# A change to a kernel

A Trainium2 kernel in raw Bass. Each change is traced through the code before it is run; then its result is given, and at the end why.

## The inputs

From the reference program:

~~~python
kernel_name = 'mk_decoder_postln_d1_seqx_r4_bb1e98'
~~~

The reference program's inputs, by name, type and shape:

~~~text
x: float32 [4, 1024, 256]
ctx_1024: float32 [4, 77, 256]
L0_attn_Wq: float32 [256, 256]
L0_attn_bq: float32 [256]
L0_attn_Wk: float32 [256, 256]
L0_attn_bk: float32 [256]
L0_attn_Wv: float32 [256, 256]
L0_attn_bv: float32 [256]
L0_attn_Wo: float32 [256, 256]
L0_attn_bo: float32 [256]
L0_attn_layerscale: float32 [256]
L0_xattn_wq_w: float32 [256, 256]
L0_xattn_wq_b: float32 [256]
L0_xattn_wk_w: float32 [256, 256]
L0_xattn_wk_b: float32 [256]
L0_xattn_wv_w: float32 [256, 256]
L0_xattn_wv_b: float32 [256]
L0_xattn_dense_w: float32 [256, 256]
L0_xattn_dense_b: float32 [256]
L0_ffn_W_r: float32 [256, 256]
L0_ffn_W_k: float32 [256, 256]
L0_ffn_W_v: float32 [256, 256]
L0_ffn_mu_r: float32 [256]
L0_ffn_mu_k: float32 [256]
~~~

## The kernel

This version passes the check below. Parts that the changes do not touch are left out, as marked.

~~~python
from contextlib import ExitStack
import numpy as np
import concourse.bass as bass
from concourse import mybir
F32 = mybir.dt.float32
F32R = mybir.dt.float32r
ALU = mybir.AluOpType
ACT = mybir.ActivationFunctionType
AX = mybir.AxisListType.X
P = 128
B, S, D = 4, 1024, 256
KC = D // P
NT = B * S // P
TB = S // P
NG = NT // 4
NJ = NT // 2
NS = NG * TB
H, DH = 16, 16
SC = 77
HC = H // KC
SP = SC + 1
FO = SP // 2
WP = HC * SP
RV = -(-WP // P)
PW = KC * WP
PPAD = WP + RV * P
EPS = 1e-5
BANK = 512
NX = 3
NXR = 2
NA = 4
NAR = 3
NY = 3
NP = 4
PIECES = ((0, 5), (5, 11), (11, H))
NARROW = 256
WIDE = 5 * SC + 1
MIDDLE = 6 * SC
WK = WIDE + NARROW
KEYS = ((0, 0, 5, 0), (0, 5, 8, WIDE), (1, 8, 11, NARROW - 3 * SC), (1, 11, H, NARROW))
PRODUCTS = (((0, 0, WIDE, 0),),
# ... lines 42 to 44 left out
    def __init__(self, sem, per=1):
        self.sem, self.per = sem, per
    def at(self, i, k=None):
        return self.sem, self.per * i + (self.per if k is None else k)
# ... lines 49 to 51 left out
    def wait_ge(self, sem, value):
        if value > self.seen.get(sem.name, 0):
            self.seen[sem.name] = value
            self.eng.wait_ge(sem, value)
def decoder_layer(nc, io):
    ctx = ExitStack()
    with ctx:
        def done(name, per=1):
            return Done(ctx.enter_context(nc.semaphore("s_" + name)), per)
        def tensor(stack, name, shape, dt=F32):
            return stack.enter_context(nc.sbuf_tensor(name, shape, dt))
        def halves(stack, name, shape):
            return tensor(stack, name + "_hi", shape, F32R), tensor(stack, name + "_lo", shape, F32R)
        big = ctx.enter_context(nc.psum_tensor("big", [P, 3 * BANK], F32))
        ring = ctx.enter_context(nc.psum_tensor("ring", [P, 5, BANK], F32))
# ... lines 67 to 73 left out
        x_bank = ring[:, 2, :]
        xd_bank = ring[:, 3, :]
        pv_bank = ring[:, 4, :]
        ty_bank, fr_bank, fk_bank = (big[:, n * BANK:(n + 1) * BANK] for n in range(3))
        fv_bank = [ring[:, 0, :], ring[:, 1, :]]
        xs = tensor(ctx, "xs", [P, NT, D])
        ident = tensor(ctx, "ident", [P, P])
        consts = tensor(ctx, "consts", [P, 12])
# ... lines 82 to 84 left out
        eps4, half4, minus4 = (consts[:, 4 * n:4 * n + 4] for n in range(3))
        st1, mv1, rs1 = tensor(ctx, "st1", [P, 4, 2, 6]), tensor(ctx, "mv1", [P, 4, 2, 2]), tensor(ctx, "rs1", [P, 4, 2])
        stl, mvl, rsl = tensor(ctx, "stl", [P, 4, 6]), tensor(ctx, "mvl", [P, 4, 2]), tensor(ctx, "rsl", [P, 4])
        st2, mv2, rs2 = tensor(ctx, "st2", [P, 2, 2, 6]), tensor(ctx, "mv2", [P, 2, 2, 2]), tensor(ctx, "rs2", [P, 2, 2])
        nb2 = tensor(ctx, "nb2", [P, 2, 2])
        nb3 = tensor(ctx, "nb3", [P, 2, 2])
        st3, mv3, rs3 = tensor(ctx, "st3", [P, 2, 2, 6]), tensor(ctx, "mv3", [P, 2, 2, 2]), tensor(ctx, "rs3", [P, 2, 2])
        with ExitStack() as ph:
            qkT0, vv0 = halves(ph, "qkT0", [P, 4, S]), halves(ph, "vv0", [P, TB, D])
# ... lines 94 to 137 left out
        with ExitStack() as ph:
            wf_raw = tensor(ph, "wf_raw", [P, 3, KC, D])
            w_f = halves(ph, "wf", [P, 3, KC, D])
            mu = tensor(ph, "mu", [P, 2, KC])
            x2T = tensor(ph, "x2T", [P, 2, KC, 2 * P + 1])
            dd = tensor(ph, "dd", [P, 2, KC, 2 * P])
            xm = tensor(ph, "xm", [P, 2, 2, KC, 2 * P])
            xmT = halves(ph, "xmT", [P, 2, 2, KC, 2 * P])
            gate = tensor(ph, "gate", [P, 3, 2 * D])
            kr = tensor(ph, "kr", [P, 2, BANK])
            kk = tensor(ph, "kk", [P, 2, BANK])
            kkT = halves(ph, "kkT", [P, 2, BANK])
            y = tensor(ph, "y", [P, NY, 2, D])
        consts_pool = done("consts_pool")
# ... lines 152 to 169 left out
        xq_pe, xq_act, xq_dve = done("xq_pe"), done("xq_act", 2), done("xq_dve", 2)
        xs_pe, mx_dve, ex_act = done("xs_pe"), done("mx_dve"), done("ex_act")
        fo_pool, sum_dve, rc_dve, pn_pool = done("fo_pool"), done("sum_dve"), done("rc_dve"), done("pn_pool")
        tp_pe, tp_act, tp_dve = done("tp_pe"), done("tp_act"), done("tp_dve")
        pv_pe, pv_act, pv_dve = done("pv_pe"), done("pv_act"), done("pv_dve")
        pw_pe, pw_act, pw_dve = done("pw_pe"), done("pw_act"), done("pw_dve")
        xd_pe, xda_dve, xds_dve, xds_pool, ln2_act, ln2_dve = (
            done("xd_pe"), done("xda_dve"), done("xds_dve", 4), done("xds_pool", 4), done("ln2_act"), done("ln2_dve"))
        wf_dve = done("wf_dve", 2)
        ty_pe, ty_act, ty_pool, xm_dve = done("ty_pe"), done("ty_act"), done("ty_pool", 2), done("xm_dve", 4)
        xmh_act, xml_pool = done("xmh_act"), done("xml_pool")
        fr_pe, fr_act, fk_pe, kr_act, kk_act, kkl_dve = (
            done("fr_pe"), done("fr_act"), done("fk_pe"), done("kr_act"), done("kk_act", 2), done("kkl_dve"))
        fv_pe, fva_dve, fvb_dve, fvs_dve, fvs_pool = (
            done("fv_pe"), done("fva_dve"), done("fvb_dve"), done("fvs_dve", 4), done("fvs_pool", 2))
        ln3_dve, ln3_act = done("ln3_dve"), done("ln3_act", 2)
        out_dma = [done(f"out_dma{n}", 16) for n in range(NY)]
        LOAD_W, LOAD_B, LOAD1, LOAD2, LOAD3 = 2, 2, 5, 12, 5
        XQW, XDW, XKW, XVW = range(4)
        MIX_R, MIX_K, VW = range(3)
        def split_product(pe, out, stationary, moving, first=True, last=True, check=True):
            n = len(stationary)
            for k in range(n):
                (sh, sl), (mh, ml) = stationary[k], moving[k]
                for q, (s_, m_) in enumerate(((sh, mh), (sh, ml), (sl, mh))):
                    mm = pe.matmul(out, s_, m_, start=first and k == 0 and q == 0,
                                   stop=last and k == n - 1 and q == 2, skip_group_check=not check)
            return mm
        def hi_lo(pair, *at):
            return tuple(t[(slice(None),) + at] for t in pair)
        def f(ap):
            return ap.bitcast(F32)
        def bc(name, n=D):
            return io[name].rearrange("(o n) -> o n", o=1).to_broadcast([P, n])
        def rows(name):
            return io[name].rearrange("(k p) n -> p k n", p=P)
        def tiles(ap, n=2):
            return ap.rearrange("p (t d) -> p t d", t=n)
# ... lines 208 to 224 left out
        with nc.Block() as block:
            @block.sync
            def _(sp):
                w = Once(sp)
                def load_xt(i):
                    if i >= NXR:
                        w.wait_ge(*xt_pool.at(i - NXR))
                    sp.dma_start(xraw[:, i % NXR], xT_dram[:, :, i * 2 * P:(i + 1) * 2 * P])\
                        .then_inc(xt_dma[i % NXR].sem, 16)
                def load_rows(g):
                    sp.dma_start(xs[:, 4 * g:4 * g + 4, :], x_dram[:, 4 * g:4 * g + 4, :]).then_inc(load_x[g].sem, 16)
                load_xt(0)
                sp.dma_start(wraw[:, :, D:2 * D], rows("wkT")).then_inc(load_w.sem, 16)
                sp.dma_start(bqk[:, 0:D], bc("bq")).then_inc(load_b.sem, 16)
                sp.dma_start(bqk[:, D:2 * D], bc("bk")).then_inc(load_b.sem, 16)
                load_xt(1)
                sp.dma_start(wv_raw[:], rows("wv")).then_inc(load1.sem, 16)
                sp.dma_start(wo_ls[:], rows("woT")).then_inc(load1.sem, 16)
                sp.dma_start(ls[:], bc("ls")).then_inc(load1.sem, 16)
                sp.dma_start(bvcol[:], io["bv"]).then_inc(load1.sem, 16)
                sp.dma_start(bo[:], bc("bo")).then_inc(load1.sem, 16)
                sp.dma_start(ident[:], io["ident"]).then_inc(load_id.sem, 16)
                for i in range(2, NJ):
                    load_xt(i)
                    if i >= 4 and i % 2 == 0:
                        load_rows((i - 4) // 2)
                load_rows(NG - 2)
                load_rows(NG - 1)
                for buffer, name in ((bqcol, "xbq"), (bkcol, "xbk")):
                    sp.dma_start(buffer[:], io[name]).then_inc(load2.sem, 16)
                sp.dma_start(bxv[:], bc("xbv")).then_inc(load2.sem, 16)
                sp.dma_start(bxd[:], bc("xbd")).then_inc(load2.sem, 16)
                w.wait_ge(*st_pe.at(3 * 16 - 1))
                for n, name in enumerate(("xwqT", "xwdT", "xwkT", "xwvT")):
                    sp.dma_start(wx_raw[:, n], rows(name)).then_inc(load2.sem, 16)
                w.wait_ge(*av_pe.at(3 * 16 - 1))
                sp.dma_start(cT[:], rows("cT")).then_inc(load2.sem, 16)
                for buffer, name in ((mask_k, "mask_k"), (mask_v, "mask_v"), (sel_raw, "sel")):
                    sp.dma_start(buffer[:], io[name]).then_inc(load2.sem, 16)
                w.wait_ge(*xs_pe.at(3 * (3 * TB - 1) + 2))
                w.wait_ge(*pw_pe.at(3 * TB // 2 - 1))
                for n, name in enumerate(("wrT", "wkcT", "wvcT")):
                    sp.dma_start(wf_raw[:, n], rows(name)).then_inc(load3.sem, 16)
                for n, name in enumerate(("mu_r", "mu_k")):
                    sp.dma_start(mu[:, n], io[name]).then_inc(load3.sem, 16)
                for i in range(NJ):
                    w.wait_ge(*ln3_act.at(i))
                    sp.dma_start(out_dram[:, 2 * i:2 * i + 2, :], y[:, i % NY]).then_inc(out_dma[i % NY].sem, 16)
                for n in range(NY):
                    w.wait_ge(*out_dma[n].at((NJ - 1 - n) // NY))
            @block.scalar
            def _(act):
                w = Once(act)
                def copy(out, in_, **kw):
                    return act.activation(out, in_, ACT.Identity, **kw)
                def xt_hi(i):
                    w.wait_ge(*xt_dma[i % NXR].at(i // NXR))
                    if i >= NX:
                        w.wait_ge(*qk_pe.at(2 * (i - NX) + 1))
                        w.wait_ge(*v_pe.at(i - NX))
                    copy(xT[0][:, i % NX], xraw[:, i % NXR]).then_inc(xt_act.sem, 1)
# ... lines 286 to 366 left out
                def mixed_hi(i, k):
                    w.wait_ge(*(pv_pe, pw_pe)[k].at(i))
                    if i >= 2:
                        w.wait_ge(*xd_pe.at(i - 2))
                    copy(oT[0][:, i % 2, k * D:(k + 1) * D], pv_bank[:, 0:D]).then_inc((pv_act, pw_act)[k].sem, 1)
                def norm2(i):
                    w.wait_ge(*xds_pool.at(i))
                    copy(xs[:, 2 * i], xs[:, 2 * i], bias=nb2[:, i % 2, 0:1], scale=rs2[:, i % 2, 0:1])\
                        .then_inc(ln2_act.sem, 1)
                def x2_copy(i):
                    w.wait_ge(*ty_pe.at(i))
                    if i == 0:
                        w.wait_ge(*xs_pe.at(3 * NT - 1))
                        w.wait_ge(*pw_pe.at(3 * TB // 2 - 1))
                        w.wait_ge(*xq_pe.at(NJ - 1))
                        w.wait_ge(*kl_pool.at(B - 1))
                        w.wait_ge(*vb_pool.at(3 * B - 1))
                        w.wait_ge(*wx_dve.at(0))
                    if i >= 2:
                        w.wait_ge(*xm_dve.at(i - 2))
                        w.wait_ge(*ty_pool.at(i - 1))
                    copy(x2T[:, i % 2, :, 1:2 * P + 1], tiles(ty_bank)).then_inc(ty_act.sem, 1)
                def mix_hi(i):
                    w.wait_ge(*xm_dve.at(i))
                    if i >= 2:
                        w.wait_ge(*fr_pe.at(i - 2))
                        w.wait_ge(*fk_pe.at(i - 2))
                    copy(xmT[0][:, i % 2].rearrange("p m k t -> p (m k t)"),
                         xm[:, i % 2].rearrange("p m k t -> p (m k t)")).then_inc(xmh_act.sem, 1)
                def gate_sigmoid(i):
                    w.wait_ge(*fr_pe.at(i))
                    if i >= 3:
                        w.wait_ge(*fva_dve.at(i - 3))
                    act.activation(gate[:, i % 3], fr_bank, ACT.Sigmoid).then_inc(fr_act.sem, 1)
                def key_relu(i):
                    w.wait_ge(*fk_pe.at(i))
                    act.activation(kr[:, i % 2], fk_bank, ACT.Relu).then_inc(kr_act.sem, 1)
                def key_squares(i):
                    w.wait_ge(*kr_act.at(i))
                    if i >= 2:
                        w.wait_ge(*kkl_dve.at(i - 2))
                        w.wait_ge(*fv_pe.at(i - 2))
                    for square in (kkT[0], kk):
                        act.activation(square[:, i % 2], kr[:, i % 2], ACT.Square).then_inc(kk_act.sem, 1)
                def norm3(i):
                    w.wait_ge(*ln3_dve.at(i))
                    for t in range(2):
                        yt = y[:, i % NY, t]
                        copy(yt, yt, bias=nb3[:, i % 2, t:t + 1], scale=rs3[:, i % 2, t:t + 1]).then_inc(ln3_act.sem, 1)
                act.dma_start(wraw[:, :, 0:D], rows("wqT")).then_inc(load_w.sem, 16)
                xt_hi(0)
                xt_hi(1)
# ... lines 419 to 451 left out
                for s in range(NJ + 4):
# ... lines 453 to 494 left out
                        query_hi(s + 2)
                    for i in (2 * (s - NJ) - 1, 2 * (s - NJ)):
                        if i >= 0:
                            x2_copy(i)
                            if i >= 3:
                                key_squares(i - 3)
                            if i >= 6:
                                norm3(i - 6)
                            if i >= 3:
                                gate_sigmoid(i - 3)
                            if i >= 1:
                                mix_hi(i - 1)
                            if i >= 2:
                                key_relu(i - 2)
                for i in range(7, NJ + 6):
                    if i == 7:
                        norm2(NJ - 1)
                    if i < NJ:
                        x2_copy(i)
                    if i - 3 < NJ:
                        key_squares(i - 3)
                    norm3(i - 6)
                    if i - 3 < NJ:
                        gate_sigmoid(i - 3)
                    if i - 1 < NJ:
                        mix_hi(i - 1)
                    if i - 2 < NJ:
                        key_relu(i - 2)
            @block.gpsimd
            def _(pool):
                w = Once(pool)
                def fold_wo():
                    w.wait_ge(*load1.at(LOAD1 - 1))
                    pool.tensor_tensor(wo_ls[:], wo_ls[:], each_tile(ls[:], KC), ALU.mult).then_inc(wo_pool.sem, 1)
                    pool.tensor_tensor(bo[:], bo[:], ls[:], ALU.mult).then_inc(wo_pool.sem, 1)
                def xt_lo(i):
# ... lines 531 to 609 left out
                def normalise(t):
                    w.wait_ge(*rc_dve.at(t))
                    pool.tensor_tensor(weights(t), weights(t), rc[:, t % 2].rearrange("p (h o) -> p h o", o=1)
                                       .to_broadcast([P, H, SP]), ALU.mult).then_inc(pn_pool.sem, 1)
                def deviation2(i):
# ... lines 615 to 618 left out
                    r, nb = rs2[:, i % 2], nb2[:, i % 2]
                    pool.tensor_tensor(r, mv2[:, i % 2, :, 1], eps4[:, 0:2], ALU.add).then_inc(xds_pool.sem, 1)
                    pool.tensor_tensor(nb, mv2[:, i % 2, :, 0], minus4[:, 0:2], ALU.mult).then_inc(xds_pool.sem, 1)
                    w.wait_ge(*xds_pool.at(i, 1))
                    pool.tensor_tensor(r, r, half4[:, 0:2], ALU.pow).then_inc(xds_pool.sem, 1)
                    w.wait_ge(*xds_pool.at(i, 3))
                    pool.tensor_tensor(nb, nb, r, ALU.mult).then_inc(xds_pool.sem, 1)
                def differences(i):
                    if i == 0:
                        w.wait_ge(*xs_pe.at(3 * NT - 1))
                        w.wait_ge(*pw_pe.at(3 * TB // 2 - 1))
                        w.wait_ge(*xq_pe.at(NJ - 1))
                        w.wait_ge(*wx_dve.at(0))
                        w.wait_ge(*kl_pool.at(B - 1))
                        w.wait_ge(*vb_pool.at(3 * B - 1))
                    if i >= 2:
                        w.wait_ge(*xm_dve.at(i - 2))
                    if i % (TB // 2) == 0:
                        pool.memset(x2T[:, i % 2, :, 0:1], 0.0).then_inc(ty_pool.sem, 1)
                    else:
                        w.wait_ge(*ty_act.at(i - 1))
                        pool.tensor_copy(x2T[:, i % 2, :, 0:1], x2T[:, (i - 1) % 2, :, 2 * P:2 * P + 1])\
                            .then_inc(ty_pool.sem, 1)
                    w.wait_ge(*ty_act.at(i))
                    w.wait_ge(*ty_pool.at(i, 1))
                    pool.tensor_tensor(dd[:, i % 2], x2T[:, i % 2, :, 1:2 * P + 1], x2T[:, i % 2, :, 0:2 * P],
                                       ALU.subtract).then_inc(ty_pool.sem, 1)
                def mix_lo(i):
                    w.wait_ge(*xmh_act.at(i))
                    hi, lo = (t[:, i % 2].rearrange("p m k t -> p (m k t)") for t in xmT)
                    pool.tensor_tensor(lo, xm[:, i % 2].rearrange("p m k t -> p (m k t)"), f(hi),
                                       ALU.subtract).then_inc(xml_pool.sem, 1)
                def deviation3(i):
                    w.wait_ge(*fvs_dve.at(i))
                    if i >= 2:
                        w.wait_ge(*ln3_act.at(i - 2))
                    r = rs3[:, i % 2]
                    pool.tensor_tensor(r, mv3[:, i % 2, :, 1], eps4[:, 0:2], ALU.add).then_inc(fvs_pool.sem, 1)
                    w.wait_ge(*fvs_pool.at(i, 1))
                    pool.tensor_tensor(r, r, half4[:, 0:2], ALU.pow).then_inc(fvs_pool.sem, 1)
                pool.memset(nlogs[:], -float(np.log(np.float32(S))))
                pool.memset(eps4, EPS)
                pool.memset(minus4, -1.0)
                pool.memset(half4, -0.5).then_inc(consts_pool.sem, 1)
                w.wait_ge(*consts_pool.at(0))
                xt_lo(0)
# ... lines 665 to 699 left out
                for s in range(NJ + 4):
# ... lines 701 to 720 left out
                        normalise(2 * s)
                    for i in (2 * (s - NJ) - 1, 2 * (s - NJ)):
                        if i >= 0:
                            differences(i)
                            if i >= 1:
                                mix_lo(i - 1)
                            if i >= 4:
                                deviation3(i - 4)
                for i in range(7, NJ + 4):
                    if i < NJ:
                        differences(i)
                    if i - 1 < NJ:
                        mix_lo(i - 1)
                    deviation3(i - 4)
            @block.vector
            def _(dve):
                w = Once(dve)
                def low_part(hi, lo, whole):
                    return dve.tensor_tensor(lo, whole, f(hi), ALU.subtract)
                def wqk_split():
                    w.wait_ge(*load_w.at(LOAD_W - 1))
                    dve.tensor_copy(w_qk[0][:], wraw[:]).then_inc(wqk_dve.sem, 1)
                    w.wait_ge(*wqk_dve.at(0, 1))
                    low_part(w_qk[0][:], w_qk[1][:], wraw[:]).then_inc(wqk_dve.sem, 1)
                def bv_wide():
                    w.wait_ge(*load1.at(LOAD1 - 1))
                    dve.tensor_copy(bvwide[:], bvcol[:].rearrange("p (k o) -> p k o", o=1)
                                    .to_broadcast([P, KC, P])).then_inc(bvwide_dve.sem, 1)
# ... lines 749 to 853 left out
                def reciprocals(t):
                    w.wait_ge(*sum_dve.at(t))
                    if t >= 2:
                        w.wait_ge(*pn_pool.at(t - 2))
                    dve.reciprocal(rc[:, t % 2], sm[:, t % 2]).then_inc(rc_dve.sem, 1)
# ... lines 859 to 881 left out
                def norm2(i):
                    w.wait_ge(*xds_pool.at(i))
                    x2 = xs[:, 2 * i + 1]
                    dve.tensor_scalar(x2, x2, mv2[:, i % 2, 1, 0:1], rs2[:, i % 2, 1:2],
                                      ALU.subtract, ALU.mult).then_inc(ln2_dve.sem, 1)
                def wf_split():
                    w.wait_ge(*load3.at(LOAD3 - 1))
                    flat = "p m k d -> p (m k d)"
                    dve.tensor_copy(w_f[0][:], wf_raw[:]).then_inc(wf_dve.sem, 1)
                    w.wait_ge(*wf_dve.at(0, 1))
                    low_part(w_f[0][:].rearrange(flat), w_f[1][:].rearrange(flat), wf_raw[:].rearrange(flat))\
                        .then_inc(wf_dve.sem, 1)
                def mixes(i):
                    w.wait_ge(*ty_pool.at(i))
                    if i >= 2:
                        w.wait_ge(*xml_pool.at(i - 2))
                    for m in range(2):
                        for k in range(KC):
                            dve.scalar_tensor_tensor(out=xm[:, i % 2, m, k], in0=dd[:, i % 2, k],
                                                     scalar=mu[:, m, k:k + 1], in1=x2T[:, i % 2, k, 0:2 * P],
                                                     op0=ALU.mult, op1=ALU.add).then_inc(xm_dve.sem, 1)
                def key_squares_lo(i):
                    w.wait_ge(*kk_act.at(i))
                    if i >= 2:
                        w.wait_ge(*fv_pe.at(i - 2))
                    low_part(*hi_lo(kkT, i % 2), kk[:, i % 2]).then_inc(kkl_dve.sem, 1)
                def gated(i):
                    w.wait_ge(*fv_pe.at(i))
                    w.wait_ge(*fr_act.at(i))
                    if i >= NY:
                        w.wait_ge(*out_dma[i % NY].at(i // NY - 1))
                    yy = y[:, i % NY]
                    dve.tensor_tensor(yy, tiles(fv_bank[i % 2]), tiles(gate[:, i % 3]), ALU.mult).then_inc(fva_dve.sem, 1)
                    w.wait_ge(*fva_dve.at(i))
                    dve.tensor_tensor(yy, yy, xs[:, 2 * i:2 * i + 2, :], ALU.add).then_inc(fvb_dve.sem, 1)
                def stats3(i):
                    yy = y[:, i % NY]
                    w.wait_ge(*fvb_dve.at(i))
                    for t in range(2):
                        dve.bn_stats(st3[:, i % 2, t], yy[:, t]).then_inc(fvs_dve.sem, 1)
                    if i >= 2:
                        w.wait_ge(*fvs_pool.at(i - 2))
                    for t in range(2):
                        w.wait_ge(*fvs_dve.at(i, 1 + t))
                        dve.bn_aggr(mv3[:, i % 2, t], st3[:, i % 2, t]).then_inc(fvs_dve.sem, 1)
                def shift3(i):
                    w.wait_ge(*fvs_pool.at(i))
                    if i >= 2:
                        w.wait_ge(*ln3_act.at(i - 2))
                    dve.scalar_tensor_tensor(out=nb3[:, i % 2], in0=mv3[:, i % 2, :, 0], scalar=-1.0,
                                             in1=rs3[:, i % 2], op0=ALU.mult, op1=ALU.mult).then_inc(ln3_dve.sem, 1)
                wqk_split()
                bv_wide()
                qk_stats(0)
# ... lines 936 to 984 left out
                for s in range(NJ + 4):
# ... lines 986 to 1035 left out
                        reciprocals(2 * s)
                    if s == NJ - 1:
                        wf_split()
                    for i in (2 * (s - NJ) - 2, 2 * (s - NJ) - 1):
                        if i >= 0:
                            mixes(i)
                            if i >= 2:
                                key_squares_lo(i - 2)
                            if i >= 3:
                                gated(i - 3)
                                stats3(i - 3)
                            if i >= 4:
                                shift3(i - 4)
                for i in range(6, NJ + 4):
                    if i < NJ:
                        mixes(i)
                    if i - 2 < NJ:
                        key_squares_lo(i - 2)
                    if i - 3 < NJ:
                        gated(i - 3)
                    if i in (8, 9):
                        norm2(NJ + i - 10)
                    if i - 3 < NJ:
                        stats3(i - 3)
                    shift3(i - 4)
            @block.tensor
            def _(pe):
                w = Once(pe)
                def transposed(out, i):
                    for k in range(KC):
                        for t in range(2):
                            mm = pe.transpose(out[:, k * D + t * P:k * D + (t + 1) * P],
                                              xs[:, 2 * i + t, k * P:(k + 1) * P], ident[:])
                    return mm
# ... lines 1070 to 1225 left out
                def x2(i):
                    w.wait_ge(*ln2_act.at(i))
                    w.wait_ge(*ln2_dve.at(i))
                    if i:
                        w.wait_ge(*ty_act.at(i - 1))
                    else:
                        w.wait_ge(*ex_act.at(3 * NT - 1))
                    transposed(ty_bank, i).then_inc(ty_pe.sem, 1)
                def receptance(i):
                    w.wait_ge(*xml_pool.at(i))
                    w.wait_ge(*wf_dve.at(0))
                    if i:
                        w.wait_ge(*fr_act.at(i - 1))
                    for t in range(2):
                        mm = split_product(pe, fr_bank[:, t * D:(t + 1) * D],
                                           [hi_lo(xmT, i % 2, MIX_R, k, slice(t * P, (t + 1) * P)) for k in range(KC)],
                                           [hi_lo(w_f, MIX_R, k) for k in range(KC)])
                    mm.then_inc(fr_pe.sem, 1)
                def mix_keys(i):
                    w.wait_ge(*xml_pool.at(i))
                    w.wait_ge(*wf_dve.at(0))
                    if i:
                        w.wait_ge(*kr_act.at(i - 1))
                    for e in range(KC):
                        mm = split_product(pe, fk_bank[:, e * D:(e + 1) * D],
                                           [hi_lo(w_f, MIX_K, k, slice(e * P, (e + 1) * P)) for k in range(KC)],
                                           [hi_lo(xmT, i % 2, MIX_K, k) for k in range(KC)])
                    mm.then_inc(fk_pe.sem, 1)
                def mix_values(i):
                    w.wait_ge(*kkl_dve.at(i))
                    if i >= 2:
                        w.wait_ge(*fva_dve.at(i - 2))
                    else:
                        w.wait_ge(*tp_dve.at(3 * NT - 2 + i))
                    for t in range(2):
                        mm = split_product(pe, fv_bank[i % 2][:, t * D:(t + 1) * D],
                                           [hi_lo(kkT, i % 2, slice(k * D + t * P, k * D + (t + 1) * P)) for k in range(KC)],
                                           [hi_lo(w_f, VW, k) for k in range(KC)])
                    mm.then_inc(fv_pe.sem, 1)
                for t in range(8):
                    qk(t)
# ... lines 1267 to 1303 left out
                for s in range(NJ + 4):
# ... lines 1305 to 1348 left out
                    for i in (2 * (s - NJ) - 1, 2 * (s - NJ)):
                        if i >= 0:
                            x2(i)
                            if i >= 4:
                                mix_values(i - 4)
                            if i >= 3:
                                receptance(i - 3)
                            if i >= 2:
                                mix_keys(i - 2)
                for i in range(7, NJ + 4):
                    if i < NJ:
                        x2(i)
                    mix_values(i - 4)
                    if i - 3 < NJ:
                        receptance(i - 3)
                    if i - 2 < NJ:
                        mix_keys(i - 2)
def shape_constants():
    row = np.arange(P)
    mask_k = (row[:, None] // DH == np.arange(HC)[None, :]).astype(np.float32) * np.float32(-DH ** -0.5)
# ... lines 1369 to 1374 left out
def kernel(**inputs):
# ... lines 1376 to 1397 left out
    for name, v in laid.items():
        v = _np.ascontiguousarray(v)
        arrays[f"in_{name}"] = v
        io[name] = nc.dram_tensor(f"in_{name}", v.shape, mybir.dt.from_np(v.dtype), kind="ExternalInput").ap()
    io["out"] = nc.dram_tensor("out_y", (B * S, D), F32, kind="ExternalOutput").ap()
# ... lines 1403 to 1406 left out
~~~

## The check

Each version is built for the chip and then run in the instruction-level simulator with its race detector on. The run must end, and the outputs must be finite and agree with the reference within bounds. A version can fail by a data race, a semaphore race, a deadlock, NaN or inf, wrong values, a read of memory that it has not written, or a refusal by the build. The simulator fills memory that was never written with NaN and refuses most reads of bytes that still belong to an earlier tile.

## Change 1, to the kernel above

~~~diff
--- before.py
+++ after.py
@@ -30,8 +30,9 @@
 NXR = 2
 NA = 4
 NAR = 3
-NY = 3
+NY = 4
 NP = 4
+TY_ONE = 8
 PIECES = ((0, 5), (5, 11), (11, H))
 NARROW = 256
 WIDE = 5 * SC + 1
@@ -74,8 +75,11 @@
         x_bank = ring[:, 2, :]
         xd_bank = ring[:, 3, :]
         pv_bank = ring[:, 4, :]
-        ty_bank, fr_bank, fk_bank = (big[:, n * BANK:(n + 1) * BANK] for n in range(3))
-        fv_bank = [ring[:, 0, :], ring[:, 1, :]]
+        fr_bank, fk_bank = big[:, 0:BANK], ring[:, 0, :]
+        xm_bank = [big[:, BANK:2 * BANK], big[:, 2 * BANK:3 * BANK]]
+        fv_bank = [ring[:, 1, :], ring[:, 4, :]]
+        def ty_bank(i):
+            return ring[:, 3 if i > TY_ONE and i % 2 else 2, :]
         xs = tensor(ctx, "xs", [P, NT, D])
         ident = tensor(ctx, "ident", [P, P])
         consts = tensor(ctx, "consts", [P, 12])
@@ -87,7 +91,6 @@
         stl, mvl, rsl = tensor(ctx, "stl", [P, 4, 6]), tensor(ctx, "mvl", [P, 4, 2]), tensor(ctx, "rsl", [P, 4])
         st2, mv2, rs2 = tensor(ctx, "st2", [P, 2, 2, 6]), tensor(ctx, "mv2", [P, 2, 2, 2]), tensor(ctx, "rs2", [P, 2, 2])
         nb2 = tensor(ctx, "nb2", [P, 2, 2])
-        nb3 = tensor(ctx, "nb3", [P, 2, 2])
         st3, mv3, rs3 = tensor(ctx, "st3", [P, 2, 2, 6]), tensor(ctx, "mv3", [P, 2, 2, 2]), tensor(ctx, "rs3", [P, 2, 2])
         with ExitStack() as ph:
             qkT0, vv0 = halves(ph, "qkT0", [P, 4, S]), halves(ph, "vv0", [P, TB, D])
@@ -139,13 +142,11 @@
             wf_raw = tensor(ph, "wf_raw", [P, 3, KC, D])
             w_f = halves(ph, "wf", [P, 3, KC, D])
             mu = tensor(ph, "mu", [P, 2, KC])
-            x2T = tensor(ph, "x2T", [P, 2, KC, 2 * P + 1])
-            dd = tensor(ph, "dd", [P, 2, KC, 2 * P])
-            xm = tensor(ph, "xm", [P, 2, 2, KC, 2 * P])
+            rest = tensor(ph, "rest", [P, 2, KC])
+            carry = tensor(ph, "carry", [P, 2, 2, KC, 2 * P + 1])
             xmT = halves(ph, "xmT", [P, 2, 2, KC, 2 * P])
             gate = tensor(ph, "gate", [P, 3, 2 * D])
             kr = tensor(ph, "kr", [P, 2, BANK])
-            kk = tensor(ph, "kk", [P, 2, BANK])
             kkT = halves(ph, "kkT", [P, 2, BANK])
             y = tensor(ph, "y", [P, NY, 2, D])
         consts_pool = done("consts_pool")
@@ -175,18 +176,17 @@
         pw_pe, pw_act, pw_dve = done("pw_pe"), done("pw_act"), done("pw_dve")
         xd_pe, xda_dve, xds_dve, xds_pool, ln2_act, ln2_dve = (
             done("xd_pe"), done("xda_dve"), done("xds_dve", 4), done("xds_pool", 4), done("ln2_act"), done("ln2_dve"))
-        wf_dve = done("wf_dve", 2)
-        ty_pe, ty_act, ty_pool, xm_dve = done("ty_pe"), done("ty_act"), done("ty_pool", 2), done("xm_dve", 4)
-        xmh_act, xml_pool = done("xmh_act"), done("xml_pool")
+        wf_dve = done("wf_dve", 3)
+        ty_pe, ca_act, ha_pool, xm_dve = done("ty_pe"), done("ca_act", 4), done("ha_pool"), done("xm_dve", 4)
+        xmh_act, xml_dve = done("xmh_act", 2), done("xml_dve", 2)
         fr_pe, fr_act, fk_pe, kr_act, kk_act, kkl_dve = (
             done("fr_pe"), done("fr_act"), done("fk_pe"), done("kr_act"), done("kk_act", 2), done("kkl_dve"))
-        fv_pe, fva_dve, fvb_dve, fvs_dve, fvs_pool = (
-            done("fv_pe"), done("fva_dve"), done("fvb_dve"), done("fvs_dve", 4), done("fvs_pool", 2))
-        ln3_dve, ln3_act = done("ln3_dve"), done("ln3_act", 2)
+        fv_pe, fva_dve, fvb_pool, fvs_dve, ln3_pool = (
+            done("fv_pe"), done("fva_dve"), done("fvb_pool"), done("fvs_dve", 4), done("ln3_pool", 4))
         out_dma = [done(f"out_dma{n}", 16) for n in range(NY)]
         LOAD_W, LOAD_B, LOAD1, LOAD2, LOAD3 = 2, 2, 5, 12, 5
         XQW, XDW, XKW, XVW = range(4)
-        MIX_R, MIX_K, VW = range(3)
+        MIX_K, MIX_R, VW = range(3)
         def split_product(pe, out, stationary, moving, first=True, last=True, check=True):
             n = len(stationary)
             for k in range(n):
@@ -263,12 +263,12 @@
                     sp.dma_start(buffer[:], io[name]).then_inc(load2.sem, 16)
                 w.wait_ge(*xs_pe.at(3 * (3 * TB - 1) + 2))
                 w.wait_ge(*pw_pe.at(3 * TB // 2 - 1))
-                for n, name in enumerate(("wrT", "wkcT", "wvcT")):
+                for n, name in enumerate(("wkcT", "wrT", "wvcT")):
                     sp.dma_start(wf_raw[:, n], rows(name)).then_inc(load3.sem, 16)
-                for n, name in enumerate(("mu_r", "mu_k")):
+                for n, name in enumerate(("mu_k", "mu_r")):
                     sp.dma_start(mu[:, n], io[name]).then_inc(load3.sem, 16)
                 for i in range(NJ):
-                    w.wait_ge(*ln3_act.at(i))
+                    w.wait_ge(*ln3_pool.at(i))
                     sp.dma_start(out_dram[:, 2 * i:2 * i + 2, :], y[:, i % NY]).then_inc(out_dma[i % NY].sem, 16)
                 for n in range(NY):
                     w.wait_ge(*out_dma[n].at((NJ - 1 - n) // NY))
@@ -373,8 +373,9 @@
                     w.wait_ge(*xds_pool.at(i))
                     copy(xs[:, 2 * i], xs[:, 2 * i], bias=nb2[:, i % 2, 0:1], scale=rs2[:, i % 2, 0:1])\
                         .then_inc(ln2_act.sem, 1)
-                def x2_copy(i):
+                def carried(i):
                     w.wait_ge(*ty_pe.at(i))
+                    w.wait_ge(*wf_dve.at(0))
                     if i == 0:
                         w.wait_ge(*xs_pe.at(3 * NT - 1))
                         w.wait_ge(*pw_pe.at(3 * TB // 2 - 1))
@@ -384,15 +385,18 @@
                         w.wait_ge(*wx_dve.at(0))
                     if i >= 2:
                         w.wait_ge(*xm_dve.at(i - 2))
-                        w.wait_ge(*ty_pool.at(i - 1))
-                    copy(x2T[:, i % 2, :, 1:2 * P + 1], tiles(ty_bank)).then_inc(ty_act.sem, 1)
+                        w.wait_ge(*ha_pool.at(i - 1))
+                    for m in range(2):
+                        for k in range(KC):
+                            copy(carry[:, i % 2, m, k, 1:2 * P + 1], ty_bank(i)[:, k * D:(k + 1) * D],
+                                 scale=rest[:, m, k:k + 1]).then_inc(ca_act.sem, 1)
                 def mix_hi(i):
-                    w.wait_ge(*xm_dve.at(i))
                     if i >= 2:
                         w.wait_ge(*fr_pe.at(i - 2))
                         w.wait_ge(*fk_pe.at(i - 2))
-                    copy(xmT[0][:, i % 2].rearrange("p m k t -> p (m k t)"),
-                         xm[:, i % 2].rearrange("p m k t -> p (m k t)")).then_inc(xmh_act.sem, 1)
+                    for m in range(2):
+                        w.wait_ge(*xm_dve.at(i, KC * (m + 1)))
+                        copy(xmT[0][:, i % 2, m].rearrange("p k t -> p (k t)"), xm_bank[m]).then_inc(xmh_act.sem, 1)
                 def gate_sigmoid(i):
                     w.wait_ge(*fr_pe.at(i))
                     if i >= 3:
@@ -406,13 +410,8 @@
                     if i >= 2:
                         w.wait_ge(*kkl_dve.at(i - 2))
                         w.wait_ge(*fv_pe.at(i - 2))
-                    for square in (kkT[0], kk):
-                        act.activation(square[:, i % 2], kr[:, i % 2], ACT.Square).then_inc(kk_act.sem, 1)
-                def norm3(i):
-                    w.wait_ge(*ln3_dve.at(i))
-                    for t in range(2):
-                        yt = y[:, i % NY, t]
-                        copy(yt, yt, bias=nb3[:, i % 2, t:t + 1], scale=rs3[:, i % 2, t:t + 1]).then_inc(ln3_act.sem, 1)
+                    act.activation(fk_bank, kr[:, i % 2], ACT.Square).then_inc(kk_act.sem, 1)
+                    act.activation(kkT[0][:, i % 2], kr[:, i % 2], ACT.Square).then_inc(kk_act.sem, 1)
                 act.dma_start(wraw[:, :, 0:D], rows("wqT")).then_inc(load_w.sem, 16)
                 xt_hi(0)
                 xt_hi(1)
@@ -495,31 +494,22 @@
                         query_hi(s + 2)
                     for i in (2 * (s - NJ) - 1, 2 * (s - NJ)):
                         if i >= 0:
-                            x2_copy(i)
-                            if i >= 3:
-                                key_squares(i - 3)
-                            if i >= 6:
-                                norm3(i - 6)
-                            if i >= 3:
-                                gate_sigmoid(i - 3)
+                            carried(i)
                             if i >= 1:
-                                mix_hi(i - 1)
-                            if i >= 2:
-                                key_relu(i - 2)
-                for i in range(7, NJ + 6):
-                    if i == 7:
-                        norm2(NJ - 1)
+                                key_relu(i - 1)
+                                key_squares(i - 1)
+                            mix_hi(i)
+                            if i >= 1:
+                                gate_sigmoid(i - 1)
+                norm2(NJ - 1)
+                for i in range(7, NJ + 1):
                     if i < NJ:
-                        x2_copy(i)
-                    if i - 3 < NJ:
-                        key_squares(i - 3)
-                    norm3(i - 6)
-                    if i - 3 < NJ:
-                        gate_sigmoid(i - 3)
-                    if i - 1 < NJ:
-                        mix_hi(i - 1)
-                    if i - 2 < NJ:
-                        key_relu(i - 2)
+                        carried(i)
+                    key_relu(i - 1)
+                    key_squares(i - 1)
+                    if i < NJ:
+                        mix_hi(i)
+                    gate_sigmoid(i - 1)
             @block.gpsimd
             def _(pool):
                 w = Once(pool)
@@ -623,7 +613,7 @@
                     pool.tensor_tensor(r, r, half4[:, 0:2], ALU.pow).then_inc(xds_pool.sem, 1)
                     w.wait_ge(*xds_pool.at(i, 3))
                     pool.tensor_tensor(nb, nb, r, ALU.mult).then_inc(xds_pool.sem, 1)
-                def differences(i):
+                def halo(i):
                     if i == 0:
                         w.wait_ge(*xs_pe.at(3 * NT - 1))
                         w.wait_ge(*pw_pe.at(3 * TB // 2 - 1))
@@ -634,28 +624,26 @@
                     if i >= 2:
                         w.wait_ge(*xm_dve.at(i - 2))
                     if i % (TB // 2) == 0:
-                        pool.memset(x2T[:, i % 2, :, 0:1], 0.0).then_inc(ty_pool.sem, 1)
+                        pool.memset(carry[:, i % 2, :, :, 0:1], 0.0).then_inc(ha_pool.sem, 1)
                     else:
-                        w.wait_ge(*ty_act.at(i - 1))
-                        pool.tensor_copy(x2T[:, i % 2, :, 0:1], x2T[:, (i - 1) % 2, :, 2 * P:2 * P + 1])\
-                            .then_inc(ty_pool.sem, 1)
-                    w.wait_ge(*ty_act.at(i))
-                    w.wait_ge(*ty_pool.at(i, 1))
-                    pool.tensor_tensor(dd[:, i % 2], x2T[:, i % 2, :, 1:2 * P + 1], x2T[:, i % 2, :, 0:2 * P],
-                                       ALU.subtract).then_inc(ty_pool.sem, 1)
-                def mix_lo(i):
-                    w.wait_ge(*xmh_act.at(i))
-                    hi, lo = (t[:, i % 2].rearrange("p m k t -> p (m k t)") for t in xmT)
-                    pool.tensor_tensor(lo, xm[:, i % 2].rearrange("p m k t -> p (m k t)"), f(hi),
-                                       ALU.subtract).then_inc(xml_pool.sem, 1)
-                def deviation3(i):
+                        w.wait_ge(*ca_act.at(i - 1))
+                        pool.tensor_copy(carry[:, i % 2, :, :, 0:1], carry[:, (i - 1) % 2, :, :, 2 * P:2 * P + 1])\
+                            .then_inc(ha_pool.sem, 1)
+                def residual3(i):
+                    w.wait_ge(*fva_dve.at(i))
+                    yy = y[:, i % NY]
+                    pool.tensor_tensor(yy, yy, xs[:, 2 * i:2 * i + 2, :], ALU.add).then_inc(fvb_pool.sem, 1)
+                def norm3(i):
                     w.wait_ge(*fvs_dve.at(i))
-                    if i >= 2:
-                        w.wait_ge(*ln3_act.at(i - 2))
                     r = rs3[:, i % 2]
-                    pool.tensor_tensor(r, mv3[:, i % 2, :, 1], eps4[:, 0:2], ALU.add).then_inc(fvs_pool.sem, 1)
-                    w.wait_ge(*fvs_pool.at(i, 1))
-                    pool.tensor_tensor(r, r, half4[:, 0:2], ALU.pow).then_inc(fvs_pool.sem, 1)
+                    pool.tensor_tensor(r, mv3[:, i % 2, :, 1], eps4[:, 0:2], ALU.add).then_inc(ln3_pool.sem, 1)
+                    w.wait_ge(*ln3_pool.at(i, 1))
+                    pool.tensor_tensor(r, r, half4[:, 0:2], ALU.pow).then_inc(ln3_pool.sem, 1)
+                    w.wait_ge(*ln3_pool.at(i, 2))
+                    for t in range(2):
+                        yt = y[:, i % NY, t]
+                        pool.tensor_scalar(yt, yt, mv3[:, i % 2, t, 0:1], rs3[:, i % 2, t:t + 1],
+                                           ALU.subtract, ALU.mult).then_inc(ln3_pool.sem, 1)
                 pool.memset(nlogs[:], -float(np.log(np.float32(S))))
                 pool.memset(eps4, EPS)
                 pool.memset(minus4, -1.0)
@@ -721,17 +709,17 @@
                         normalise(2 * s)
                     for i in (2 * (s - NJ) - 1, 2 * (s - NJ)):
                         if i >= 0:
-                            differences(i)
-                            if i >= 1:
-                                mix_lo(i - 1)
+                            halo(i)
+                            if i >= 3:
+                                residual3(i - 3)
                             if i >= 4:
-                                deviation3(i - 4)
+                                norm3(i - 4)
                 for i in range(7, NJ + 4):
                     if i < NJ:
-                        differences(i)
-                    if i - 1 < NJ:
-                        mix_lo(i - 1)
-                    deviation3(i - 4)
+                        halo(i)
+                    if i - 3 < NJ:
+                        residual3(i - 3)
+                    norm3(i - 4)
             @block.vector
             def _(dve):
                 w = Once(dve)
@@ -891,45 +879,49 @@
                     w.wait_ge(*wf_dve.at(0, 1))
                     low_part(w_f[0][:].rearrange(flat), w_f[1][:].rearrange(flat), wf_raw[:].rearrange(flat))\
                         .then_inc(wf_dve.sem, 1)
+                    dve.tensor_scalar(rest[:], mu[:], -1.0, 1.0, ALU.mult, ALU.add).then_inc(wf_dve.sem, 1)
                 def mixes(i):
-                    w.wait_ge(*ty_pool.at(i))
-                    if i >= 2:
-                        w.wait_ge(*xml_pool.at(i - 2))
+                    if i == 0:
+                        w.wait_ge(*ex_act.at(3 * NT - 1))
+                    else:
+                        w.wait_ge(*xml_dve.at(i - 1))
+                    w.wait_ge(*ha_pool.at(i))
+                    w.wait_ge(*ca_act.at(i))
                     for m in range(2):
                         for k in range(KC):
-                            dve.scalar_tensor_tensor(out=xm[:, i % 2, m, k], in0=dd[:, i % 2, k],
-                                                     scalar=mu[:, m, k:k + 1], in1=x2T[:, i % 2, k, 0:2 * P],
+                            dve.scalar_tensor_tensor(out=xm_bank[m][:, k * D:(k + 1) * D], in0=ty_bank(i)[:, k * D:(k + 1) * D],
+                                                     scalar=mu[:, m, k:k + 1], in1=carry[:, i % 2, m, k, 0:2 * P],
                                                      op0=ALU.mult, op1=ALU.add).then_inc(xm_dve.sem, 1)
+                def mix_lo(i):
+                    if i >= 2:
+                        w.wait_ge(*fr_pe.at(i - 2))
+                        w.wait_ge(*fk_pe.at(i - 2))
+                    for m in range(2):
+                        w.wait_ge(*xmh_act.at(i, m + 1))
+                        hi, lo = (t[:, i % 2, m].rearrange("p k t -> p (k t)") for t in xmT)
+                        low_part(hi, lo, xm_bank[m]).then_inc(xml_dve.sem, 1)
                 def key_squares_lo(i):
                     w.wait_ge(*kk_act.at(i))
                     if i >= 2:
                         w.wait_ge(*fv_pe.at(i - 2))
-                    low_part(*hi_lo(kkT, i % 2), kk[:, i % 2]).then_inc(kkl_dve.sem, 1)
+                    low_part(*hi_lo(kkT, i % 2), fk_bank).then_inc(kkl_dve.sem, 1)
                 def gated(i):
                     w.wait_ge(*fv_pe.at(i))
                     w.wait_ge(*fr_act.at(i))
                     if i >= NY:
                         w.wait_ge(*out_dma[i % NY].at(i // NY - 1))
-                    yy = y[:, i % NY]
-                    dve.tensor_tensor(yy, tiles(fv_bank[i % 2]), tiles(gate[:, i % 3]), ALU.mult).then_inc(fva_dve.sem, 1)
-                    w.wait_ge(*fva_dve.at(i))
-                    dve.tensor_tensor(yy, yy, xs[:, 2 * i:2 * i + 2, :], ALU.add).then_inc(fvb_dve.sem, 1)
+                    dve.tensor_tensor(y[:, i % NY], tiles(fv_bank[i % 2]), tiles(gate[:, i % 3]), ALU.mult)\
+                        .then_inc(fva_dve.sem, 1)
                 def stats3(i):
                     yy = y[:, i % NY]
-                    w.wait_ge(*fvb_dve.at(i))
+                    w.wait_ge(*fvb_pool.at(i))
                     for t in range(2):
                         dve.bn_stats(st3[:, i % 2, t], yy[:, t]).then_inc(fvs_dve.sem, 1)
                     if i >= 2:
-                        w.wait_ge(*fvs_pool.at(i - 2))
+                        w.wait_ge(*ln3_pool.at(i - 2))
                     for t in range(2):
                         w.wait_ge(*fvs_dve.at(i, 1 + t))
                         dve.bn_aggr(mv3[:, i % 2, t], st3[:, i % 2, t]).then_inc(fvs_dve.sem, 1)
-                def shift3(i):
-                    w.wait_ge(*fvs_pool.at(i))
-                    if i >= 2:
-                        w.wait_ge(*ln3_act.at(i - 2))
-                    dve.scalar_tensor_tensor(out=nb3[:, i % 2], in0=mv3[:, i % 2, :, 0], scalar=-1.0,
-                                             in1=rs3[:, i % 2], op0=ALU.mult, op1=ALU.mult).then_inc(ln3_dve.sem, 1)
                 wqk_split()
                 bv_wide()
                 qk_stats(0)
@@ -1036,28 +1028,29 @@
                         reciprocals(2 * s)
                     if s == NJ - 1:
                         wf_split()
-                    for i in (2 * (s - NJ) - 2, 2 * (s - NJ) - 1):
+                    for i in (2 * (s - NJ) - 1, 2 * (s - NJ)):
                         if i >= 0:
+                            if i >= 1:
+                                mix_lo(i - 1)
+                            if i >= 3:
+                                stats3(i - 3)
                             mixes(i)
                             if i >= 2:
-                                key_squares_lo(i - 2)
-                            if i >= 3:
-                                gated(i - 3)
-                                stats3(i - 3)
-                            if i >= 4:
-                                shift3(i - 4)
-                for i in range(6, NJ + 4):
+                                gated(i - 2)
+                            if i >= 1:
+                                key_squares_lo(i - 1)
+                for i in range(7, NJ + 3):
+                    if i - 1 < NJ:
+                        mix_lo(i - 1)
+                    stats3(i - 3)
                     if i < NJ:
                         mixes(i)
                     if i - 2 < NJ:
-                        key_squares_lo(i - 2)
-                    if i - 3 < NJ:
-                        gated(i - 3)
-                    if i in (8, 9):
-                        norm2(NJ + i - 10)
-                    if i - 3 < NJ:
-                        stats3(i - 3)
-                    shift3(i - 4)
+                        gated(i - 2)
+                    if i in (7, 8):
+                        norm2(NJ + i - 9)
+                    if i - 1 < NJ:
+                        key_squares_lo(i - 1)
             @block.tensor
             def _(pe):
                 w = Once(pe)
@@ -1226,26 +1219,33 @@
                 def x2(i):
                     w.wait_ge(*ln2_act.at(i))
                     w.wait_ge(*ln2_dve.at(i))
-                    if i:
-                        w.wait_ge(*ty_act.at(i - 1))
+                    if i == 0:
+                        w.wait_ge(*xq_dve.at(NJ - 1))
+                    elif i <= TY_ONE:
+                        w.wait_ge(*xm_dve.at(i - 1))
                     else:
-                        w.wait_ge(*ex_act.at(3 * NT - 1))
-                    transposed(ty_bank, i).then_inc(ty_pe.sem, 1)
+                        w.wait_ge(*xda_dve.at(NJ - 1))
+                        w.wait_ge(*xm_dve.at(i - 2))
+                    transposed(ty_bank(i), i).then_inc(ty_pe.sem, 1)
                 def receptance(i):
-                    w.wait_ge(*xml_pool.at(i))
+                    w.wait_ge(*xml_dve.at(i, MIX_R + 1))
                     w.wait_ge(*wf_dve.at(0))
                     if i:
                         w.wait_ge(*fr_act.at(i - 1))
+                    else:
+                        w.wait_ge(*ex_act.at(3 * NT - 1))
                     for t in range(2):
                         mm = split_product(pe, fr_bank[:, t * D:(t + 1) * D],
                                            [hi_lo(xmT, i % 2, MIX_R, k, slice(t * P, (t + 1) * P)) for k in range(KC)],
                                            [hi_lo(w_f, MIX_R, k) for k in range(KC)])
                     mm.then_inc(fr_pe.sem, 1)
                 def mix_keys(i):
-                    w.wait_ge(*xml_pool.at(i))
+                    w.wait_ge(*xml_dve.at(i, MIX_K + 1))
                     w.wait_ge(*wf_dve.at(0))
                     if i:
-                        w.wait_ge(*kr_act.at(i - 1))
+                        w.wait_ge(*kkl_dve.at(i - 1))
+                    else:
+                        w.wait_ge(*tp_dve.at(3 * NT - 2))
                     for e in range(KC):
                         mm = split_product(pe, fk_bank[:, e * D:(e + 1) * D],
                                            [hi_lo(w_f, MIX_K, k, slice(e * P, (e + 1) * P)) for k in range(KC)],
@@ -1255,8 +1255,10 @@
                     w.wait_ge(*kkl_dve.at(i))
                     if i >= 2:
                         w.wait_ge(*fva_dve.at(i - 2))
+                    elif i:
+                        w.wait_ge(*pw_dve.at(NJ - 1))
                     else:
-                        w.wait_ge(*tp_dve.at(3 * NT - 2 + i))
+                        w.wait_ge(*tp_dve.at(3 * NT - 1))
                     for t in range(2):
                         mm = split_product(pe, fv_bank[i % 2][:, t * D:(t + 1) * D],
                                            [hi_lo(kkT, i % 2, slice(k * D + t * P, k * D + (t + 1) * P)) for k in range(KC)],
@@ -1349,20 +1351,18 @@
                     for i in (2 * (s - NJ) - 1, 2 * (s - NJ)):
                         if i >= 0:
                             x2(i)
-                            if i >= 4:
-                                mix_values(i - 4)
-                            if i >= 3:
-                                receptance(i - 3)
                             if i >= 2:
-                                mix_keys(i - 2)
-                for i in range(7, NJ + 4):
+                                mix_values(i - 2)
+                            if i >= 1:
+                                mix_keys(i - 1)
+                                receptance(i - 1)
+                for i in range(7, NJ + 2):
                     if i < NJ:
                         x2(i)
-                    mix_values(i - 4)
-                    if i - 3 < NJ:
-                        receptance(i - 3)
-                    if i - 2 < NJ:
-                        mix_keys(i - 2)
+                    mix_values(i - 2)
+                    if i - 1 < NJ:
+                        mix_keys(i - 1)
+                        receptance(i - 1)
 def shape_constants():
     row = np.arange(P)
     mask_k = (row[:, None] // DH == np.arange(HC)[None, :]).astype(np.float32) * np.float32(-DH ** -0.5)
~~~

### Trace

1. Hunks in order.
- Constants: `NY` 3→4, `TY_ONE = 8`.
- PSUM: `fr_bank` big 0, `xm_bank` big 1 and 2, `fk_bank` ring 0, `fv_bank` ring 1 and 4, `ty_bank(i)` ring 2, or ring 3 for odd i above 8.
- SBUF: `nb3`, `x2T`, `dd`, `xm`, `kk` go; `rest` and `carry` come; `y` has four slots.
- Semaphores: `wf_dve` per 3, `ca_act` 4, `ha_pool` 1, `xmh_act` 2, `xml_dve` 2, `fvb_pool` 1, `ln3_pool` 4. MIX_K=0, MIX_R=1.
- Sync: load order of weights and mu, output wait.
- ACT: `carried`, split `mix_hi`, `key_squares` into `fk_bank`, new order.
- Pool: `halo`, `residual3`, `norm3`.
- DVE: `rest`, `mixes`, `mix_lo`, `gated`, `stats3`, new order.
- PE: new waits and order.

2. Is the arithmetic kept? Old: (x − prev)·mu + prev. New: `carry` = x·rest with rest = −mu+1, and `mixes` gives x·mu + carry shifted by one column. These are equal. The memset zero at i%4==0 stays, TB//2 being 4. `wkcT, wrT` and `mu_k, mu_r` are both swapped along with MIX_K/MIX_R, so the slots agree.

3. Operands. `mixes` has one PSUM tensor input (`ty_bank`), `carry` in SBUF and fp32 output to PSUM. `low_part(hi, lo, xm_bank[m])` and the one on `fk_bank` each read one PSUM tensor. Square writes fp32 to PSUM. Pool touches only `carry`, `y`, `xs`, `mv3`, `rs3`, all SBUF. All are legal.

4. Space: 20496 bytes per partition leave with x2T, dd, xm, kk; 16+8224 come, plus 2048 for y. It shrinks. Phase buffers overlay older ones. `rest` sits just behind the 16 bytes of `mu`, and is written at s=15 in `wf_split`, before the i==0 waits that guarded `x2T`. Could a live tensor be there? `mu` itself lands at 18432..18448 under the same load3 waits (xs_pe 71, pw_pe 11). The overlaid layout is left out, so whether a live tensor begins right behind `mu` stays open; nothing printed shows one.

5. First users of the moved banks. `mixes(0)` waits `ex_act.at(95)` before big 1 and 2; `receptance(0)` waits it for big 0. Ring 0: `mix_keys(0)` waits `tp_dve.at(94)`; ring 1: `mix_values(0)` waits `tp_dve.at(95)`. The old code mapped exactly those counts to rings 0 and 1. Ring 4: `mix_values(1)` waits `pw_dve.at(15)`. Ring 2: `xq_dve.at(15)`. Ring 3 at i=9: `xda_dve.at(15)`. The bodies of the old readers are partly left out.

6. `ty_bank` reuse. i=1..8 stay in ring 2 and wait xm_dve(i−1); i=9 takes ring 3; i=10 takes ring 2 and waits xm_dve(8), its last user; i=11 waits xm_dve(9). ACT's reads are covered because `mixes(i)` waits `ca_act.at(i)`, so ACT and DVE never read that bank together.

7. `carry` slots. `carried(i)` waits xm_dve(i−2), and ha_pool(i−1), whose copy reads column 256 of slot (i−2)%2. `halo(i)` waits xm_dve(i−2) and ca_act(i−1). `mixes(i)` waits ha_pool(i) and ca_act(i). For i=5: counts 6 and 24. Ordered.

8. `xm_bank`. `mix_hi` m=0 waits 4i+2, while DVE fills the other bank. `mix_lo` m waits 2i+m+1, so ACT has left bank m. `mixes(i)` waits xml_dve = 2i, which implies both earlier readers. `xmT` rewrites in both halves wait fr_pe and fk_pe of i−2; those matmuls waited xml_dve, so the DVE read of hi is past too.

9. `fk_bank`: PE writes; ACT reads (kr_act), then writes Square after `kr_act.at(i)`; DVE reads after kk_act=2i+2; PE rewrites after kkl_dve(i−1). No two engines meet there. `kr[i%2]` is rewritten after fk_pe(i), which implies kkl_dve(i−1) and so the squares of i−2.

10. The tail. y[i%4]: DVE mult, Pool add after fva_dve, DVE stats after fvb_pool, Pool norm after fvs_dve, DMA after ln3_pool=4i+4. Is `mv3` overwritten early? `stats3` waits ln3_pool(i−2) before `bn_aggr`. `rs3` is rewritten after fvs_dve(i), which implies that same wait. `st3`: `fvb_pool(i)` follows fva_dve(i), issued at trip i+2, after stats3(i−2) at trip i+1. The Trainium skill's pages on DMA call for the full increment; `gated(4)` waits 16 on out_dma[0], and the final waits use (15−n)//4=3, count 64 each, matching four DMAs per slot.

11. Deadlock, steady trip i. PE x2(i) needs xm(i−1), from the prior DVE trip, up to i=8, and xm(i−2) from i=9. ACT carried(i) follows. DVE mix_lo(i−1) needs mix_hi(i−1) from the prior ACT trip; PE mix_keys(i−1) needs it and kkl(i−2). ACT relu and squares(i−1) follow; DVE mixes(i) needs only carried and halo; ACT mix_hi(i) follows. gated(i−2) needs mix_values(i−2), issued before mix_keys(i−1), and the sigmoid of the prior trip. key_squares_lo(i−1) needs the squares. Pool residual3(i−3) needs gated(i−3) from the prior DVE trip, and stats3(i−3) needs it back; Pool reaches it after halo(i), which needs ca_act(i−1). No cycle.

12. First trips. At s=16 all run i=0: mixes(0) needs ca_act(0) and ACT reaches carried(0) before mix_hi(0). At s=17 PE mix_keys(0) waits tp_dve(94) and mix_values(0) tp_dve(95); at s=18 mix_values(1) waits pw_dve(15). The tp waits come earlier than before (formerly at s=18 and s=19), so the last transposes must be issued on PE by s=17. `normalise(2 * s)` in the loop suggests tile 31 is finished about s=16, but `tp_parts` calls and `mixed` calls are left out. A hang is possible there, not shown.

13. Last trips. ACT ends at 16 (relu, squares, sigmoid of 15); PE at 17 (values 15); DVE at 18 (stats 15); Pool at 19 (norm 15). DVE norm2(14), (15) at trips 7, 8 precede x2(14), x2(15); ACT norm2(15) stays ahead of trip 7. Every count is produced.

14. Weighing: no fault is found in printed lines. The riskiest new access is the PE write to ring 0 at `mix_keys(0)`, closed for data by `w.wait_ge(*tp_dve.at(3 * NT - 2))`, its schedule position resting on unseen calls; then `rest` in overlaid space. The forecast is that it should pass.

Verdict before the run: it passes the check (chance of passing: 81 in 100).

### Result

The version passed the check. It also gave the right result on a Trainium2 chip.

## Why change 1 passed

A near version failed with a data race:

~~~text
PsumBankConflict: PSUM bank conflict (core 0): DVE READ(ring) and the earlier Activation READ(ring) both use PSUM bank 5, partitions 0-31, and nothing orders them: the earlier instruction is Activation instruction #916 and engine DVE is only synchronized with Activation instructions through #913.
Prior Instruction I-1738 : ACT Activation out=[dt.float32@carry_set+772:[[2056, 128], [1, 256]]] in=[dt.float32@ring_set+1280:[[2560, 128], [1, 256]], 0, dt.float32@rest_set+3:[[4, 128], [1, 1]], 0] func=ActivationFunctionType.Identity  update:S[s_ca_act]++1
[cut]
~~~

From that version to this one:

~~~diff
--- before.py
+++ after.py
@@ -887,7 +887,7 @@
                         w.wait_ge(*xml_dve.at(i - 1))
                     w.wait_ge(*ha_pool.at(i))
+                    w.wait_ge(*ca_act.at(i))
                     for m in range(2):
                         for k in range(KC):
-                            w.wait_ge(*ca_act.at(i, KC * m + k + 1))
                             dve.scalar_tensor_tensor(out=xm_bank[m][:, k * D:(k + 1) * D], in0=ty_bank(i)[:, k * D:(k + 1) * D],
                                                      scalar=mu[:, m, k:k + 1], in1=carry[:, i % 2, m, k, 0:2 * P],
~~~

The riskiest place is the transpose bank: ACT's `carried(i)` and DVE's `mixes(i)` both read `ty_bank(i)`. `w.wait_ge(*ca_act.at(i))` keeps them apart. It demands 4i+4, so all four scaled copies have finished before DVE's first read of the bank. Later, `x2` waits on `xm_dve` before PE reuses it.

The near version waited `ca_act.at(i, KC * m + k + 1)` inside the loop. With m=k=0 that is one copy only. Each wait covered the `carry` piece being read, but not the remaining ACT reads of the same bank.

The message fits. `big` holds three banks, so bank 5 is `ring` index 2. `ring_set+1280` is 2·512+256, that is k=1. `carry_set+772` is 514+257+1, that is slot 0, m=1, k=1, the fourth copy. DVE was synchronized through #913, likely the first copy, while #916 is the fourth.

The rule comes from the message and from the Trainium skill's PSUM page: two engines on one bank and quadrant collide, reads against reads included. No chip run of the near version is shown; by that page, its two reads would do harm wherever they overlap in time. The passing version also gave the right result on the chip.

The trace in hindsight. The forecast was right. Step 6 decided it: "ACT and DVE never read that bank together", closed by `ca_act.at(i)`, exactly what the near version lacked. Step 14 ranked ring 0 as riskiest instead.

Step 11 is false in "DVE mixes(i) needs only carried and halo": it also waits `xml_dve.at(i - 1)`, and `ex_act` at i=0. Its own engine's earlier `mix_lo(i - 1)` supplies the former, so no cycle follows. Step 3 is incomplete in "Pool touches only `carry`, `y`, `xs`, `mv3`, `rs3`": `norm3` also reads `eps4` and `half4`, which are slices of the SBUF tensor `consts`, so its conclusion holds.

Steps 4, 5 and 12 rested on left-out lines (the overlaid layout, old bank readers, transpose calls), and step 12's "about s=16" was a guess. The result settles those doubts for this build: no overlay fault, no bank race and no hang appeared.

To carry over. When a change lets a second engine read a PSUM bank that another engine reads in pieces, check that its first access waits for the last piece: a wait matched to each piece of data orders the data but not the bank.
